# A change to a kernel

A Trainium2 kernel in Tile for eight cores. Each change is traced through the code before it is run; then its result is given, and at the end why.

## The inputs

From the reference program:

~~~python
kernel_name = 'mk_metaformer_d1_conv_nchw256_r4_f57372'
_drawn_inputs = setup_float32
def setup_float32(seed: int=0):
    np.random.seed(seed)
    _w = jnp.asarray
    def _rec_inputs():
        import jax
        import jax.numpy as jnp
        _gk = jax.random.key(0)
        x = -7.109e-05 + 0.9999 * jax.random.normal(jax.random.fold_in(_gk, 1), (16, 64, 32, 32), jnp.float32)
        return x
    x = _rec_inputs()
    def _L0_conv_setup():
        import jax, jax.numpy as jnp
        import numpy as np
        B, C, H, W_ = (16, 64, 32, 32)
        key = jax.random.key(0)
        k1, k2 = jax.random.split(key)
        x = jax.random.normal(k1, (B, C, H, W_), dtype=jnp.float32)
        Wm = jax.random.normal(k2, (C, C), dtype=jnp.float32) * (1.0 / np.sqrt(C))
        b = jnp.zeros((C,), dtype=jnp.float32)
        return {'x': x, 'W': Wm, 'b': b}
    _L0_conv_all = _L0_conv_setup()
    _L0_conv_in = {k: v for k, v in _L0_conv_all.items() if k in ('W', 'b')}
    del _L0_conv_all
    def _L0_ffn_setup():
        import math
        import jax, jax.numpy as jnp
        import numpy as np
        CAPACITY_FACTOR = 1.25
        key = jax.random.key(0)
        ks = jax.random.split(key, 5)
        B, L, D, F, E = (8, 2048, 64, 256, 8)
        h = jax.random.normal(ks[0], (B, L, D), dtype=jnp.float32)
        gate_w = jax.random.normal(ks[1], (D, E), dtype=jnp.float32) * 0.02
        gate_b = jnp.zeros((E,), dtype=jnp.float32)
        w1 = jax.random.normal(ks[2], (E, D, F), dtype=jnp.float32) * (1.0 / math.sqrt(D))
        b1 = jnp.zeros((E, F), dtype=jnp.float32)
        w2 = jax.random.normal(ks[3], (E, F, D), dtype=jnp.float32) * (1.0 / math.sqrt(F))
        b2 = jnp.zeros((E, D), dtype=jnp.float32)
        return {'h': h, 'gate_w': gate_w, 'gate_b': gate_b, 'w1': w1, 'b1': b1, 'w2': w2, 'b2': b2}
    _L0_ffn_all = _L0_ffn_setup()
    _L0_ffn_in = {k: v for k, v in _L0_ffn_all.items() if k in ('gate_w', 'gate_b', 'w1', 'b1', 'w2', 'b2')}
    del _L0_ffn_all
    return {'x': x, 'L0_conv_W': _L0_conv_in['W'], 'L0_conv_b': _L0_conv_in['b'], 'L0_ffn_gate_w': _L0_ffn_in['gate_w'], 'L0_ffn_gate_b': _L0_ffn_in['gate_b'], 'L0_ffn_w1': _L0_ffn_in['w1'], 'L0_ffn_b1': _L0_ffn_in['b1'], 'L0_ffn_w2': _L0_ffn_in['w2'], 'L0_ffn_b2': _L0_ffn_in['b2']}
def setup_float32(seed=0):
    import zlib
    import numpy as np
    out = dict(_drawn_inputs(seed))
    spreads = {'L0_conv_b': (0.0, 0.529),
     'L0_ffn_gate_b': (0.0, 0.1),
     'L0_ffn_b1': (0.0, 0.8),
     'L0_ffn_b2': (0.0, 0.8)}
    factors = {}
    for name, (base, spread) in spreads.items():
        noise = np.random.default_rng([zlib.crc32(name.encode()), seed]).standard_normal(out[name].shape)
        drawn = base * np.exp(spread * noise) if base else spread * noise
        out[name] = jnp.asarray(drawn.astype(out[name].dtype))
    for name, factor in factors.items():
        out[name] = (out[name] * factor).astype(out[name].dtype)
    return out
def setup_inputs():
    return {k: jnp.asarray(v).astype(jnp.bfloat16) for k, v in setup_float32(0).items()}
~~~

## The kernel

This version passes the check below.

~~~python
import numpy as np
import ml_dtypes
from concourse import mybir, bass
from concourse.libnrt import (
    PhysicalAddress,
    get_dma_mask_from_physical,
    logical_to_physical_core_id,
)
CAP = 2560.0
def input_shard_spec():
    return {"x": (("core_a", "core_b", "hbm"), None, None, None)}
def _consts():
    I64 = np.eye(64)
    J64 = np.ones((64, 64))
    C = I64 - J64 / 64.0
    Z = np.zeros((64, 64))
    cm = np.block([[C, Z], [Z, C]])
    dup0 = np.block([[C, C], [Z, Z]])
    dup1 = np.block([[Z, Z], [C, C]])
    blk = np.block([[J64, Z], [Z, J64]]) / 64.0
    ident = np.eye(128)
    p = np.arange(128)
    tri = (p[:, None] < p[None, :]).astype(np.float64)
    e = p % 8
    s = (p // 8 % 2) * 8 + p // 16
    trs = ((s[:, None] < s[None, :]) & (e[:, None] == e[None, :])).astype(np.float64)
    etot = (e[:, None] == np.arange(8)[None, :]).astype(np.float64)
    blk2 = np.zeros((128, 2))
    blk2[:64, 0] = 1 / 64.0
    blk2[64:, 1] = 1 / 64.0
    bm16 = np.zeros((128, 16))
    bm16[:64, :8] = 1
    bm16[64:, 8:] = 1
    sums = np.block([[Z, I64, Z], [Z, I64, Z]])
    sel = np.zeros((128, 2, 4, 128))
    for b in range(2):
        for j in range(4):
            for l in range(2):
                sel[b * 8 + 2 * j + l, b, j, l * 64:(l + 1) * 64] = 1.0
    sel = sel.reshape(128, 1024)
    ramp = np.tile(np.arange(8, 0, -1)[None, :], (128, 1))
    ones = np.ones((128, 1))
    dI = np.concatenate([I64, I64], axis=0)
    a = np.concatenate([cm, dI, blk2, bm16, blk, ident, ramp, ones], axis=1)
    b = np.concatenate([dup0, dup1, tri, trs, etot, sums, sel], axis=1)
    bf = ml_dtypes.bfloat16
    return a.astype(bf), b.astype(bf)
def kernel(tc, ins, outs):
    nc = tc.nc
    bf = mybir.dt.bfloat16
    f32 = mybir.dt.float32
    ALU = mybir.AluOpType
    ACT = mybir.ActivationFunctionType
    AX = mybir.AxisListType
    V, S, G, T = nc.vector, nc.scalar, nc.gpsimd, nc.tensor
    ca_np, cb_np = _consts()
    ca_d = nc.inline_tensor(ca_np, name="ca")
    cb_d = nc.inline_tensor(cb_np, name="cb")
    lt = np.zeros((8, 64), np.float32)
    for r in range(8):
        lt[r, : 8 * r] = 1.0
    lt_d = nc.inline_tensor(lt, name="lt")
    with (
        tc.sbuf_pool(name="sbuf", bufs=1) as sb,
        tc.psum_pool(name="ps", bufs=1) as pp,
        tc.tile_pool(name="dr", bufs=1, space=bass.MemoryType.DRAM) as dr,
    ):
        def tl(name, shape, dt=bf):
            return sb.tile(shape, dt, name=name)
        cnt = [0]
        def bank(b, shape, dt=f32):
            cnt[0] += 1
            return pp.tile(shape, dt, name=f"b{b}_{cnt[0]}", offset=b * 2048)
        ENG = mybir.EngineType
        with tc.manual_schedule(engines={ENG.PE, ENG.Activation, ENG.DVE, ENG.Pool}):
            _body(tc, ins, outs, tl, bank, dr, ca_d, cb_d, lt_d, ca_np.shape[1], cb_np.shape[1])
def _body(tc, ins, outs, tl, bank, dr, ca_d, cb_d, lt_d, NA, NB):
    nc = tc.nc
    bf = mybir.dt.bfloat16
    f32 = mybir.dt.float32
    ALU = mybir.AluOpType
    ACT = mybir.ActivationFunctionType
    AX = mybir.AxisListType
    V, S, G, T = nc.vector, nc.scalar, nc.gpsimd, nc.tensor
    HS = (0, 1)
    def mm(out, lhsT, rhs, start=True, stop=True):
        T.matmul(out, lhsT, rhs, start=start, stop=stop)
    def tt(out, in0, in1, op):
        V.tensor_tensor(out=out, in0=in0, in1=in1, op=op)
    xsrc = ins["x"][:, :, :, :].rearrange("b c h w -> (b c) (h w)")
    x = [tl(f"x{h}", [128, 512]) for h in HS]
    NC = 210
    ca = tl("ca_sb", [128, NA - NC])
    cmt = tl("cmt", [128, NC])
    cb = tl("cb_sb", [128, NB])
    wg = tl("wg", [64, 73])
    gbb = tl("gbb", [128, 8])
    b1p = tl("b1p", [128, 512])
    b2p = tl("b2p", [128, 128])
    oti = [tl(f"oti{h}", [128, 512]) for h in HS]
    w1 = tl("w1", [128, 4, 256])
    w2 = tl("w2", [128, 2, 8, 64])
    ltm = tl("ltm", [1, 64], f32)
    land = [tl(f"land{q}", [128, 8, 256]) for q in range(5)]
    W, gw = ins["L0_conv_W"], ins["L0_ffn_gate_w"]
    cbv = ins["L0_conv_b"][:].rearrange("(c o) -> c o", o=1)
    b1, b2 = ins["L0_ffn_b1"], ins["L0_ffn_b2"]
    nc.sync.dma_start(out=cmt[:], in_=ca_d[:, 0:NC])
    nc.scalar.dma_start(out=x[0][:], in_=xsrc[:, 0:512])
    S.preload_act_table_set("natural_log_exp_and_others")
    nc.gpsimd.dma_start(out=wg[:, 64:65], in_=cbv)
    nc.sync.dma_start(out=wg[:, 0:64], in_=W[:, :])
    nc.gpsimd.dma_start(out=wg[:, 65:73], in_=gw[:, :])
    nc.sync.dma_start(out=x[1][:], in_=xsrc[:, 512:1024])
    nc.gpsimd.dma_start(out=gbb[:], in_=ins["L0_ffn_gate_b"][:].rearrange("(o e) -> o e", o=1).broadcast_to([128, 8]))
    nc.sync.dma_start(out=ca[:], in_=ca_d[:, NC:NA])
    nc.sync.dma_start(out=cb[:], in_=cb_d[:, :])
    G.memset(oti[0][:], 0.0)
    G.memset(b1p[:], 0.0)
    G.memset(b2p[:], 0.0)
    G.memset(oti[1][:], 0.0)
    nc.sync.dma_start(out=w1[:], in_=ins["L0_ffn_w1"][:, :, :].rearrange("(j l) c f -> (l c) j f", l=2))
    for b in range(2):
        nc.sync.dma_start(out=b1p[16 + 8 * b:24 + 8 * b, 256 * b:256 * b + 256], in_=b1[:, :])
    for k in range(2):
        nc.sync.dma_start(out=w2[:, k], in_=ins["L0_ffn_w2"][:, k * 128:(k + 1) * 128, :].rearrange("e f d -> f e d"))
    for b in range(2):
        nc.sync.dma_start(out=b2p[16 + 8 * b:24 + 8 * b, 64 * b:64 * b + 64], in_=b2[:, :])
    pid = nc.sync.partition_id()
    nc.sync.dma_start(out=ltm[:], in_=lt_d[bass.ds(pid, 1), :])
    otd = [dr.tile([2, 16, 256], bf, name=f"otd{h}") for h in HS]
    def cutter(t):
        o = [0]
        def cut(n):
            a = t[:, o[0]:o[0] + n]
            o[0] += n
            return a
        return cut
    cut = cutter(cmt)
    cm, dI, blk2, bm16 = [cut(n) for n in (128, 64, 2, 16)]
    cut = cutter(ca)
    blk, ident, ramp, ones1 = [cut(n) for n in (128, 128, 8, 1)]
    cut = cutter(cb)
    dup0, dup1, tri, trs, etot, sums, sel = [cut(n) for n in (128, 128, 128, 128, 8, 192, 1024)]
    dup = cb[:, 0:256]
    e6 = tl("e6", [128, 1], f32)
    V.memset(e6[:], 1e-6)
    e5 = tl("e5", [128, 1], f32)
    V.memset(e5[:], 1e-5)
    onesf = tl("onesf", [1, 128], f32)
    V.memset(onesf[:], 1.0)
    cmf = tl("cmf", [128, 128], f32)
    PH = [slice(64 * b, 64 * b + 64) for b in range(2)]
    XC = [bank(h, [128, 512]) for h in HS]
    sq = [tl(f"sq{h}", [128, 512]) for h in HS]
    xb = [tl(f"xb{h}", [128, 512]) for h in HS]
    xr = bank(5, [128, 64])
    dW = bank(6, [128, 64])
    nbp = bank(4, [128, 1])
    gwp = bank(7, [128, 8])
    for b in range(2):
        mm(xr[PH[b]], x[0][PH[b], 0:1].broadcast_to([64, 64]), cm[PH[b], PH[b]])
    for b in range(2):
        mm(dW[PH[b]], dI[0:64], wg[:, 0:64])
    mm(XC[0][:], cm, x[0][:])
    for b in range(2):
        mm(nbp[PH[b]], dI[0:64], wg[:, 64:65])
    for b in range(2):
        mm(gwp[PH[b]], cm[0:64, 0:64], wg[:, 65:73])
    mm(XC[1][:], cm, x[1][:])
    Ws = tl("Ws", [128, 64], f32)
    V.tensor_copy(out=Ws[:], in_=dW[:])
    zj = tl("zj", [128, 2, 64], f32)
    gs = tl("gs", [128, 5], f32)
    vz, zn, rs0, eg, g = [gs[:, k:k + 1] for k in range(5)]
    S.activation(zj[:, 0], xr[:], ACT.Square, scale=0.125, accum_out=vz)
    V.scalar_tensor_tensor(out=zj[:, 1], in0=xr[:], scalar=-1.0, in1=Ws[:], op0=ALU.mult, op1=ALU.mult, accum_out=zn)
    lz = tl("lz", [128, 1], f32)
    nb = tl("nb", [128, 1], f32)
    eg1 = tl("eg1", [128, 1], f32)
    V.tensor_scalar(out=nb[:], in0=nbp[:], scalar1=-1.0, scalar2=None, op0=ALU.mult)
    S.activation(lz[:], vz, ACT.Ln, bias=e6[:])
    S.activation(rs0, lz[:], ACT.Exp, scale=-0.5)
    S.activation(sq[0][:], XC[0][:], ACT.Square)
    S.activation(eg, zn, ACT.Exp, scale=rs0, bias=nb[:])
    S.activation(sq[1][:], XC[1][:], ACT.Square)
    gwc = tl("gwc", [128, 18], f32)
    gwh = tl("gwh", [128, 2, 16])
    gbf = tl("gbf", [128, 8], f32)
    V.tensor_copy(out=gwc[:, 16:18], in_=blk2)
    b2e = lambda a: a.rearrange("p (b e) -> p b e", b=2)
    tt(b2e(gwc[:, 0:16]), gwp[:].unsqueeze(1).broadcast_to([128, 2, 8]), b2e(bm16), ALU.mult)
    V.tensor_copy(out=cmf[:], in_=cm)
    V.tensor_scalar(out=eg1[:], in0=eg, scalar1=1.0, scalar2=None, op0=ALU.add)
    V.reciprocal(out=g, in_=eg1[:])
    GQ = tl("GQ", [128, 18], f32)
    V.tensor_scalar(out=GQ[:], in0=gwc[:], scalar1=g, scalar2=None, op0=ALU.mult)
    V.tensor_copy(out=gwh[:, 0], in_=gwc[:, 0:16])
    tt(gwh[:, 1], gwc[:, 0:16], gwh[:, 0], ALU.subtract)
    rsq = tl("rsq", [128, 4])
    V.tensor_scalar(out=rsq[:, 0:2], in0=GQ[:, 16:18], scalar1=2.0, scalar2=None, op0=ALU.mult)
    V.tensor_scalar(out=rsq[:, 2:4], in0=GQ[:, 16:18], scalar1=g, scalar2=None, op0=ALU.mult)
    xtile = lambda t: x[t // 4][:, (t % 4) * 128:(t % 4 + 1) * 128]
    stile = lambda t: sq[t // 4][:, (t % 4) * 128:(t % 4 + 1) * 128]
    qp = bank(5, [128, 18])
    mm(qp[:], cmf[:], GQ[:])
    TE = bank(4, [128, 8, 18])
    for t in range(8):
        mm(TE[:, t, 0:16], xtile(t), gwh[:, 0], True, False)
        mm(TE[:, t, 0:16], xtile(t), gwh[:, 1], False, True)
        mm(TE[:, t, 16:18], stile(t), blk2)
    gqh = tl("gqh", [128, 2, 18])
    V.tensor_copy(out=gqh[:, 0], in_=qp[:])
    tt(gqh[:, 1], qp[:], gqh[:, 0], ALU.subtract)
    TL = bank(6, [128, 8, 22])
    for t in range(8):
        mm(TL[:, t, 0:18], xtile(t), gqh[:, 0], True, False)
        mm(TL[:, t, 0:18], xtile(t), gqh[:, 1], False, True)
        mm(TL[:, t, 18:22], stile(t), rsq[:])
    VB = [bank(2 + h, [128, 512]) for h in HS]
    for h in HS:
        mm(VB[h][:], blk, sq[h][:])
    sm = lambda n: tl(n, [128, 8, 2], f32)
    lv, cc1, ss1, lv2, r2, sq2 = [sm(n) for n in ("lv", "cc1", "ss1", "lv2", "r2", "sq2")]
    RR = tl("RR", [128, 8, 3, 2], f32)
    W6 = tl("W6", [128, 8, 3, 2], f32)
    hm2 = lambda n, dt=f32: [tl(f"{n}{h}", [128, 4, 2], dt) for h in HS]
    mx, pr, gm = hm2("mx"), hm2("pr"), hm2("gm", bf)
    s8 = lambda n, dt=f32: [tl(f"{n}{h}", [128, 4, 2, 8], dt) for h in HS]
    L, E_ = s8("L"), s8("E")
    Gm = s8("Gm", bf)
    OO = [tl(f"OO{h}", [128, 4, 32]) for h in HS]
    OH = tl("OH", [128, 8, 16])
    bc = lambda a: a.unsqueeze(3).broadcast_to([128, 4, 2, 8])
    f16 = lambda a: a.rearrange("p t b e -> p (t b) e")
    f2 = lambda a: a.rearrange("p t k b -> p t (k b)")
    ts = lambda h: slice(4 * h, 4 * h + 4)
    lnv = [tl(f"lnv{h}", [128, 512], f32) for h in HS]
    Rb = [tl(f"Rb{h}", [128, 512]) for h in HS]
    t1 = [tl(f"t1{h}", [128, 512]) for h in HS]
    S.activation(lv[:], TE[:, :, 16:18], ACT.Ln, bias=e6[:])
    S.activation(RR[:, :, 0:2], lv[:].unsqueeze(2).broadcast_to([128, 8, 2, 2]), ACT.Exp, scale=-0.5)
    S.activation(RR[:, :, 2], lv[:], ACT.Exp, scale=-1.0)
    for h in HS:
        V.tensor_copy(out=xb[h][:], in_=XC[h][:])
    S.activation(lnv[0][:], VB[0][:], ACT.Ln, bias=e6[:])
    S.activation(Rb[0][:], lnv[0][:], ACT.Exp, scale=-0.5)
    gdup = tl("gdup", [128, 256])
    V.tensor_scalar(out=gdup[:], in0=dup, scalar1=g, scalar2=None, op0=ALU.mult)
    V.tensor_copy(out=gbf[:], in_=gbb[:])
    tt(f2(W6[:]), TL[:, :, 16:22], f2(RR[:]), ALU.mult)
    for h in HS:
        tt(L[h][:], TL[:, ts(h), 0:16].rearrange("p t (b e) -> p t b e", b=2), bc(RR[:, ts(h), 0]), ALU.mult)
        if h == 0:
            tt(cc1[:], W6[:, :, 0], W6[:, :, 0], ALU.mult)
            tt(ss1[:], W6[:, :, 1], W6[:, :, 2], ALU.add)
    tt(cc1[:], TE[:, :, 16:18], cc1[:], ALU.subtract)
    tt(L[0][:], TE[:, ts(0), 0:16].rearrange("p t (b e) -> p t b e", b=2), L[0][:], ALU.add)
    tt(ss1[:], ss1[:], cc1[:], ALU.add)
    tt(L[1][:], TE[:, ts(1), 0:16].rearrange("p t (b e) -> p t b e", b=2), L[1][:], ALU.add)
    S.activation(lv2[:], ss1[:], ACT.Ln, bias=e5[:])
    S.activation(r2[:], lv2[:], ACT.Exp, scale=-0.5)
    S.activation(sq2[:], lv2[:], ACT.Exp, scale=0.5)
    ov = lambda h, k: OO[h][:, :, 16 * k:16 * k + 16].rearrange("p t (b e) -> p t b e", b=2)
    def route(h):
        tt(L[h][:], L[h][:], bc(r2[:, ts(h)]), ALU.mult)
        tt(f16(L[h][:]), f16(L[h][:]), gbf[:].unsqueeze(1).broadcast_to([128, 8, 8]), ALU.add)
        V.tensor_reduce(out=mx[h][:], in_=L[h][:], axis=AX.X, op=ALU.max)
        yield
        tt(L[h][:], L[h][:], bc(mx[h][:]), ALU.subtract)
        V.scalar_tensor_tensor(out=f16(Gm[h][:]), in0=f16(L[h][:]), scalar=0.0, in1=ramp.unsqueeze(1).broadcast_to([128, 8, 8]), op0=ALU.is_ge, op1=ALU.mult)
        V.tensor_reduce(out=gm[h][:], in_=Gm[h][:], axis=AX.X, op=ALU.max)
        tt(ov(h, 0), Gm[h][:], bc(gm[h][:]), ALU.is_equal)
        tt(ov(h, 1), ov(h, 0), bc(sq2[:, ts(h)]), ALU.mult)
        V.tensor_copy(out=OH[:, ts(h)], in_=OO[h][:, :, 0:16])
        S.activation(E_[h][:], L[h][:], ACT.Exp)
        yield
    S.activation(lnv[1][:], VB[1][:], ACT.Ln, bias=e6[:])
    S.activation(Rb[1][:], lnv[1][:], ACT.Exp, scale=-0.5)
    G.tensor_tensor(out=t1[1][:], in0=xb[1][:], in1=Rb[1][:], op=ALU.mult)
    tt(t1[0][:], xb[0][:], Rb[0][:], ALU.mult)
    route0, route1 = route(0), route(1)
    hdt = [tl(f"hd{h}", [128, 2, 2, 256]) for h in HS]
    hd = [hdt[q // 2][:, q % 2].rearrange("p b t -> p (b t)") for q in range(4)]
    qs = lambda q: slice((q % 2) * 256, (q % 2) * 256 + 256)
    HB = (2, 3, 1, 7)
    wb = bank(5, [128, 512])
    def warm(n):
        for _ in range(n):
            mm(wb[:], ident, x[0][:])
    def mkhd(h):
        hp = [bank(HB[2 * h + b], [128, 512]) for b in range(2)]
        for b in range(2):
            mm(hp[b][:], dup[:, b * 128:(b + 1) * 128], x[h][:], True, False)
        for b in range(2):
            mm(hp[b][:], gdup[:, b * 128:(b + 1) * 128], t1[h][:], False, True)
        for b in range(2):
            S.activation(hdt[h][:, :, b], hp[b][:].rearrange("p (q t) -> p q t", q=2), ACT.Copy)
    next(route0)
    mkhd(0)
    mkhd(1)
    next(route0)
    M = [tl(f"M{q}", [128, 4, 512]) for q in range(4)]
    xm = [tl(f"xm{i}", [128, 4, 512]) for i in range(2)]
    pot = bank(6, [32, 2, 512], bf)
    def mkot(h):
        for t in range(4):
            T.transpose(pot[:, h, t * 128:(t + 1) * 128], OO[h][:, t], ident)
        V.tensor_copy(out=oti[h][0:32, :], in_=pot[:, h])
        for b in range(2):
            for q in range(2):
                if h or q:
                    nc.sync.dma_start(
                        out=otd[h][q].rearrange("(l j b) t -> b j l t", l=2, b=2)[b],
                        in_=oti[h][8 * b:8 * b + 8, q * 256:(q + 1) * 256])
        for q in (2 * h, 2 * h + 1):
            if q:
                for l in range(2):
                    nc.sync.dma_start(
                        out=M[q][64 * l:64 * l + 64].rearrange("c j t -> c (j t)"),
                        in_=otd[h][q % 2, 8 * l:8 * l + 8].rearrange("r t -> (r t)").unsqueeze(0).broadcast_to([64, 2048]))
    next(route1)
    mkot(0)
    next(route1)
    OHf = OH[:].rearrange("p t k -> p (t k)")
    csb = tl("csb", [128, 1])
    csp = bank(0, [128, 1])
    csB = csb[:].broadcast_to([128, 128])
    warm(1)
    pm = [bank(2 + j, [128, 2, 256]) for j in range(4)]
    for j in range(4):
        for b in range(2):
            mm(pm[j][:, b], sel[:, (b * 4 + j) * 128:(b * 4 + j + 1) * 128], oti[0][:, 0:256])
    mm(csp[:], OHf, ones1)
    fl = lambda a: a[:].rearrange("p a b -> p (a b)")
    tt(xm[0][:, 0], fl(pm[0]), hd[0], ALU.mult)
    tp = bank(0, [128, 8])
    for j in (1, 2, 3, 0):
        S.activation(M[0][:, j], fl(pm[j]), ACT.Copy)
        if j:
            tt(xm[0][:, j], M[0][:, j], hd[0], ALU.mult)
        if j == 1:
            V.tensor_copy(out=csb[:], in_=csp[:])
            mm(tp[:], csB, etot)
    pay = tl("pay", [1, 8], f32)
    V.tensor_copy(out=pay[:], in_=tp[0:1, :])
    mkot(1)
    for h in HS:
        V.tensor_reduce(out=pr[h][:], in_=E_[h][:], axis=AX.X, op=ALU.add)
    for h in HS:
        V.reciprocal(out=pr[h][:], in_=pr[h][:])
    for h in HS:
        tt(pr[h][:], pr[h][:], r2[:, ts(h)], ALU.mult)
    hm = [[tl(f"hm{i}{f}", [128, 512]) for f in range(2)] for i in range(2)]
    ym = [[tl(f"ym{i}{b}", [128, 4, 256]) for b in range(2)] for i in range(2)]
    ys = [[tl(f"ys{i}{b}", [128, 2, 256]) for b in range(2)] for i in range(2)]
    yb = [tl(f"yb{b}", [128, 4, 256]) for b in range(2)]
    tmp = [tl(f"tmp{i}", [128, 256], f32) for i in range(2)]
    outq = [tl(f"outq{q}", [128, 256]) for q in range(5)]
    pkc = [tl(f"pkc{h}", [128, 512]) for h in HS]
    x1 = [tl(f"x1{h}", [128, 512], f32) for h in HS]
    def ffn_x(q):
        tt(xm[q % 2][:], M[q][:], hd[q].unsqueeze(1).broadcast_to([128, 4, 512]), ALU.mult)
    def ffn_a(q):
        i = q % 2
        for f in range(2):
            z = bank(f, [128, 512])
            for j in range(4):
                mm(z[:], w1[:, j, f * 128:(f + 1) * 128], xm[i][:, j], j == 0, False)
            for b in range(2):
                mm(z[:, b * 256:(b + 1) * 256], b1p[:, b * 256 + f * 128:b * 256 + (f + 1) * 128], oti[q // 2][:, qs(q)], False, b == 1)
            S.activation(hm[i][f][:], z[:], ACT.Relu)
    def ffn_b(q, b, direct=False):
        i = q % 2
        y = bank(2 + 2 * b, [128, 4, 256])
        bs = slice(b * 256, (b + 1) * 256)
        for j0 in range(2):
            for k, j in ((0, j0), (0, j0 + 2), (1, j0), (1, j0 + 2)):
                mm(y[:, j], w2[:, k, 2 * j:2 * j + 2, :].rearrange("p e d -> p (e d)"), hm[i][k][:, bs], k == 0, k == 1)
        if direct:
            tt(ym[i][b][:], y[:], M[q][:, :, bs], ALU.mult)
        else:
            S.activation(yb[b][:], y[:], ACT.Copy)
            tt(ym[i][b][:], yb[b][:], M[q][:, :, bs], ALU.mult)
        if q < 3:
            tt(ys[i][b][:], ym[i][b][:, 0:2], ym[i][b][:, 2:4], ALU.add)
            tt(ys[i][b][:, 0], ys[i][b][:, 0], ys[i][b][:, 1], ALU.add)
    def ffn_c(q):
        i = q % 2
        py = bank(7, [128, 256])
        mm(py[:], b2p[:], oti[q // 2][:, qs(q)], True, False)
        for b in range(2):
            mm(py[:], sums[:, 64 - 64 * b:192 - 64 * b], ys[i][b][:, 0], False, b == 1)
        tt(tmp[i][:], py[:], pkc[q // 2][:, qs(q)], ALU.mult)
        tt(outq[q][:], tmp[i][:], x1[q // 2][:, qs(q)], ALU.add)
    def ffn_last(b):
        q, i = 3, 1
        py = bank(7 - b, [128, 256])
        ps = slice(64 * b, 64 * b + 64)
        mm(py[:], b2p[:], oti[1][:, qs(q)], True, False)
        for j in range(4):
            mm(py[:], sums[:, 64 - 64 * b:192 - 64 * b], ym[i][b][:, j], False, j == 3)
        tt(tmp[i][ps], py[ps], pkc[1][ps, qs(q)], ALU.mult)
        tt(outq[q + b][ps], tmp[i][ps], x1[1][ps, qs(q)], ALU.add)
    ffn_a(0)
    every = tl("every", [1, 8, 8], f32)
    with tc.collective(replica_groups=[list(range(8))], shared_outs=[every[:], *[l[:] for l in land]], sems=7) as cc:
        cc.remote_dma_broadcast_einops(every[:], pay[:], remote_sem=cc.sems[0], repeat="R p f -> S p R f")
        cc.wait_inc(cc.sems[0], 16, acquire=[every[:]])
        for h in HS:
            xg = tl(f"xg{h}", [128, 512])
            V.tensor_scalar(out=xg[:], in0=t1[h][:], scalar1=g, scalar2=None, op0=ALU.mult)
            G.tensor_tensor(out=x1[h][:], in0=xg[:], in1=x[h][:], op=ALU.add)
        masked = tl("masked", [1, 8, 8], f32)
        tt(masked[:], every[:], ltm[:].rearrange("p (r e) -> p r e", r=8), ALU.mult)
        base = tl("base", [1, 8], f32)
        V.tensor_reduce(out=base[:], in_=masked[:].rearrange("p r e -> p e r"), axis=AX.X, op=ALU.add)
        rkp = bank(4, [128, 16, 8])
        rkf = rkp[:].rearrange("p s e -> p (s e)")
        mm(rkf, tri, OHf, True, False)
        mm(rkf, csB, trs, False, False)
        mm(rkp[:], onesf[:], base[:].unsqueeze(1).broadcast_to([1, 16, 8]), False, True)
        rk = tl("rk", [128, 16, 8], f32)
        pos = tl("pos", [128, 16], f32)
        tt(rk[:], rkp[:], OHf.rearrange("p (s e) -> p s e", e=8), ALU.mult)
        V.tensor_reduce(out=pos[:], in_=rk[:], axis=AX.X, op=ALU.add)
        pkx = tl("pkx", [128, 8, 2, 64])
        for h in HS:
            pk = tl(f"pk{h}", [128, 4, 2])
            V.scalar_tensor_tensor(out=pk[:], in0=pos[:].rearrange("p (t b) -> p t b", b=2)[:, ts(h)], scalar=CAP, in1=pr[h][:], op0=ALU.is_lt, op1=ALU.mult)
            G.tensor_copy(out=pkx[:, ts(h)], in_=pk[:].unsqueeze(3).broadcast_to([128, 4, 2, 64]))
        ffn_x(1)
        ffn_b(0, 0)
        ffn_b(0, 1)
        def mkpk(h):
            pkp = bank(6, [128, 512])
            for t in range(4):
                mm(pkp[:, t * 128:(t + 1) * 128], pkx[:, 4 * h + t].rearrange("p b d -> p (b d)"), ident)
            S.activation(pkc[h][:], pkp[:], ACT.Copy)
        od = outs[0][:, :, :, :].rearrange("(r b) c h w -> (b c) r (h w)", b=2)
        def ship(*parts):
            ets = [mybir.EngineType.Pool, mybir.EngineType.SP] + [mybir.EngineType.Activation] * (len(parts) > 1)
            for arm in tc.SwitchCoreId(ets, n=128):
                rank = arm.logical % 8
                phys = lambda rr: logical_to_physical_core_id(arm.logical - rank + rr, arm.node_id_4, trn_type="TRN2")
                root = phys(0)
                mask = lambda rr: get_dma_mask_from_physical(phys(rr), root)
                if rank:
                    pa = PhysicalAddress.from_phys(root, node_id=arm.node_id_4)
                    n = bin(mask(rank)).count("1")
                    for k, o in enumerate(parts):
                        ps = PS[o]
                        cc.remote_dma(land[o][ps, rank], outq[o][ps], remote_sem=cc.sems[1 + o], pid=pa.pnc, routing_id=pa.rid, dma_engine_mask=mask(rank), local_sem=cc.sems[6])
                    cc.wait_inc(cc.sems[6], n * len(parts), acquire_for_writing=[outq[o][PS[o]] for o in parts], block_collective=True)
                else:
                    tot = sum(bin(mask(rr)).count("1") for rr in range(1, 8))
                    cc.wait_entry_barrier(synchronizes=[land[o][:] for o in parts])
                    engs = (nc.sync, nc.scalar)
                    for k, o in enumerate(parts):
                        ps, cs = PS[o], CS[o]
                        engs[k].dma_start(out=od[ps, 0, cs], in_=outq[o][ps])
                    for k, o in enumerate(parts):
                        ps, cs = PS[o], CS[o]
                        cc.wait_inc(cc.sems[1 + o], tot, acquire=[land[o][ps]])
                        engs[k].dma_start(out=od[ps, 1:8, cs], in_=land[o][ps, 1:8])
        PS = [slice(0, 128)] * 3 + [slice(0, 64), slice(64, 128)]
        CS = [slice(256 * o, 256 * o + 256) for o in (0, 1, 2, 3, 3)]
        ffn_a(1)
        mkpk(0)
        ffn_x(2)
        ffn_c(0)
        ship(0)
        ffn_b(1, 0)
        ffn_b(1, 1)
        ffn_x(3)
        ffn_a(2)
        mkpk(1)
        ffn_c(1)
        ship(1)
        ffn_b(2, 0)
        ffn_b(2, 1)
        ffn_a(3)
        ffn_c(2)
        ship(2)
        ffn_b(3, 0)
        ffn_b(3, 1, True)
        ffn_last(0)
        ffn_last(1)
        ship(3, 4)
~~~

## The check

Each version is built for the chip and then run in the instruction-level simulator with its race detector on. The run must end, and the outputs must be finite and agree with the reference within bounds. A version can fail by a data race, a semaphore race, a deadlock, NaN or inf, wrong values, a read of memory that it has not written, or a refusal by the build. The simulator fills memory that was never written with NaN and refuses most reads of bytes that still belong to an earlier tile. Tile gives a tile its slot at its first write; tiles of one tag take their slots in the order in which the code first writes them, while other ready work may be reordered; a deadlock over slots is found when the kernel is built. The race detector takes semaphore waits and drains, with what follows from them, as order. Queue order serves between TensorE's matmuls and transposes, except in the row-tile case below; on another engine it does not order a compute instruction's write after an earlier compute instruction's read, whatever the distance. It also counts as data races, when nothing orders them, two engines on one PSUM bank and 32-partition quadrant, reads included; two matmuls from different row tiles of one tiling mode into one bank and quadrant; and two Pool instructions in which different Q7 cores both read or both write the same 16 partitions, the cores being counted from each operand's start partition. A wait on an engine's compute instruction covers its earlier compute instructions. Most reads of SBUF or PSUM bytes last written under another tensor's name are refused, padding included.

## Change 1, to the kernel above

~~~diff
--- before.py
+++ after.py
@@ -32,19 +32,19 @@
     bm16[:64, :8] = 1
     bm16[64:, 8:] = 1
     sums = np.block([[Z, I64, Z], [Z, I64, Z]])
-    sel = np.zeros((128, 2, 4, 128))
+    sel = np.zeros((16, 2, 4, 128))
     for b in range(2):
         for j in range(4):
             for l in range(2):
                 sel[b * 8 + 2 * j + l, b, j, l * 64:(l + 1) * 64] = 1.0
-    sel = sel.reshape(128, 1024)
+    sel = sel.reshape(16, 1024)
     ramp = np.tile(np.arange(8, 0, -1)[None, :], (128, 1))
     ones = np.ones((128, 1))
     dI = np.concatenate([I64, I64], axis=0)
-    a = np.concatenate([cm, dI, blk2, bm16, blk, ident, ramp, ones], axis=1)
-    b = np.concatenate([dup0, dup1, tri, trs, etot, sums, sel], axis=1)
+    a = np.concatenate([cm, dI, blk2, bm16, blk, ident, ramp, ones, dup0, dup1], axis=1)
+    b = np.concatenate([tri, trs, etot, sums], axis=1)
     bf = ml_dtypes.bfloat16
-    return a.astype(bf), b.astype(bf)
+    return a.astype(bf), b.astype(bf), sel.astype(bf)
 def kernel(tc, ins, outs):
     nc = tc.nc
     bf = mybir.dt.bfloat16
@@ -53,9 +53,10 @@
     ACT = mybir.ActivationFunctionType
     AX = mybir.AxisListType
     V, S, G, T = nc.vector, nc.scalar, nc.gpsimd, nc.tensor
-    ca_np, cb_np = _consts()
+    ca_np, cb_np, sel_np = _consts()
     ca_d = nc.inline_tensor(ca_np, name="ca")
     cb_d = nc.inline_tensor(cb_np, name="cb")
+    sel_d = nc.inline_tensor(sel_np, name="sel")
     lt = np.zeros((8, 64), np.float32)
     for r in range(8):
         lt[r, : 8 * r] = 1.0
@@ -73,8 +74,8 @@
             return pp.tile(shape, dt, name=f"b{b}_{cnt[0]}", offset=b * 2048)
         ENG = mybir.EngineType
         with tc.manual_schedule(engines={ENG.PE, ENG.Activation, ENG.DVE, ENG.Pool}):
-            _body(tc, ins, outs, tl, bank, dr, ca_d, cb_d, lt_d, ca_np.shape[1], cb_np.shape[1])
-def _body(tc, ins, outs, tl, bank, dr, ca_d, cb_d, lt_d, NA, NB):
+            _body(tc, ins, outs, tl, bank, pp, dr, ca_d, cb_d, sel_d, lt_d, ca_np.shape[1], cb_np.shape[1])
+def _body(tc, ins, outs, tl, bank, pp, dr, ca_d, cb_d, sel_d, lt_d, NA, NB):
     nc = tc.nc
     bf = mybir.dt.bfloat16
     f32 = mybir.dt.float32
@@ -95,7 +96,8 @@
     cb = tl("cb_sb", [128, NB])
     wg = tl("wg", [64, 73])
     gbb = tl("gbb", [128, 8])
-    b1p = tl("b1p", [128, 512])
+    b1r = tl("b1r", [8, 256])
+    sel = tl("sel_sb", [16, 1024])
     b2p = tl("b2p", [128, 128])
     oti = [tl(f"oti{h}", [128, 512]) for h in HS]
     w1 = tl("w1", [128, 4, 256])
@@ -114,18 +116,17 @@
     nc.sync.dma_start(out=x[1][:], in_=xsrc[:, 512:1024])
     nc.gpsimd.dma_start(out=gbb[:], in_=ins["L0_ffn_gate_b"][:].rearrange("(o e) -> o e", o=1).broadcast_to([128, 8]))
     nc.sync.dma_start(out=ca[:], in_=ca_d[:, NC:NA])
-    nc.sync.dma_start(out=cb[:], in_=cb_d[:, :])
     G.memset(oti[0][:], 0.0)
-    G.memset(b1p[:], 0.0)
     G.memset(b2p[:], 0.0)
     G.memset(oti[1][:], 0.0)
     nc.sync.dma_start(out=w1[:], in_=ins["L0_ffn_w1"][:, :, :].rearrange("(j l) c f -> (l c) j f", l=2))
-    for b in range(2):
-        nc.sync.dma_start(out=b1p[16 + 8 * b:24 + 8 * b, 256 * b:256 * b + 256], in_=b1[:, :])
+    nc.sync.dma_start(out=b1r[:], in_=b1[:, :])
+    nc.sync.dma_start(out=sel[:], in_=sel_d[:, :])
+    nc.sync.dma_start(out=cb[:], in_=cb_d[:, :])
     for k in range(2):
         nc.sync.dma_start(out=w2[:, k], in_=ins["L0_ffn_w2"][:, k * 128:(k + 1) * 128, :].rearrange("e f d -> f e d"))
     for b in range(2):
-        nc.sync.dma_start(out=b2p[16 + 8 * b:24 + 8 * b, 64 * b:64 * b + 64], in_=b2[:, :])
+        nc.sync.dma_start(out=b2p[32 + 8 * b:40 + 8 * b, 64 * b:64 * b + 64], in_=b2[:, :])
     pid = nc.sync.partition_id()
     nc.sync.dma_start(out=ltm[:], in_=lt_d[bass.ds(pid, 1), :])
     otd = [dr.tile([2, 16, 256], bf, name=f"otd{h}") for h in HS]
@@ -139,10 +140,9 @@
     cut = cutter(cmt)
     cm, dI, blk2, bm16 = [cut(n) for n in (128, 64, 2, 16)]
     cut = cutter(ca)
-    blk, ident, ramp, ones1 = [cut(n) for n in (128, 128, 8, 1)]
+    blk, ident, ramp, ones1, dup = [cut(n) for n in (128, 128, 8, 1, 256)]
     cut = cutter(cb)
-    dup0, dup1, tri, trs, etot, sums, sel = [cut(n) for n in (128, 128, 128, 128, 8, 192, 1024)]
-    dup = cb[:, 0:256]
+    tri, trs, etot, sums = [cut(n) for n in (128, 128, 8, 192)]
     e6 = tl("e6", [128, 1], f32)
     V.memset(e6[:], 1e-6)
     e5 = tl("e5", [128, 1], f32)
@@ -153,7 +153,6 @@
     PH = [slice(64 * b, 64 * b + 64) for b in range(2)]
     XC = [bank(h, [128, 512]) for h in HS]
     sq = [tl(f"sq{h}", [128, 512]) for h in HS]
-    xb = [tl(f"xb{h}", [128, 512]) for h in HS]
     xr = bank(5, [128, 64])
     dW = bank(6, [128, 64])
     nbp = bank(4, [128, 1])
@@ -162,28 +161,25 @@
         mm(xr[PH[b]], x[0][PH[b], 0:1].broadcast_to([64, 64]), cm[PH[b], PH[b]])
     for b in range(2):
         mm(dW[PH[b]], dI[0:64], wg[:, 0:64])
-    mm(XC[0][:], cm, x[0][:])
     for b in range(2):
         mm(nbp[PH[b]], dI[0:64], wg[:, 64:65])
     for b in range(2):
         mm(gwp[PH[b]], cm[0:64, 0:64], wg[:, 65:73])
-    mm(XC[1][:], cm, x[1][:])
+    for h in HS:
+        mm(XC[h][:], cm, x[h][:])
     Ws = tl("Ws", [128, 64], f32)
     V.tensor_copy(out=Ws[:], in_=dW[:])
     zj = tl("zj", [128, 2, 64], f32)
-    gs = tl("gs", [128, 5], f32)
-    vz, zn, rs0, eg, g = [gs[:, k:k + 1] for k in range(5)]
+    gs = tl("gs", [128, 8], f32)
+    vz, zn, rs0, eg, g, lz, nb, eg1 = [gs[:, k:k + 1] for k in range(8)]
     S.activation(zj[:, 0], xr[:], ACT.Square, scale=0.125, accum_out=vz)
+    S.activation(lz, vz, ACT.Ln, bias=e6[:])
+    S.activation(rs0, lz, ACT.Exp, scale=-0.5)
+    V.tensor_scalar(out=nb, in0=nbp[:], scalar1=-1.0, scalar2=None, op0=ALU.mult)
     V.scalar_tensor_tensor(out=zj[:, 1], in0=xr[:], scalar=-1.0, in1=Ws[:], op0=ALU.mult, op1=ALU.mult, accum_out=zn)
-    lz = tl("lz", [128, 1], f32)
-    nb = tl("nb", [128, 1], f32)
-    eg1 = tl("eg1", [128, 1], f32)
-    V.tensor_scalar(out=nb[:], in0=nbp[:], scalar1=-1.0, scalar2=None, op0=ALU.mult)
-    S.activation(lz[:], vz, ACT.Ln, bias=e6[:])
-    S.activation(rs0, lz[:], ACT.Exp, scale=-0.5)
-    S.activation(sq[0][:], XC[0][:], ACT.Square)
-    S.activation(eg, zn, ACT.Exp, scale=rs0, bias=nb[:])
-    S.activation(sq[1][:], XC[1][:], ACT.Square)
+    S.activation(eg, zn, ACT.Exp, scale=rs0, bias=nb)
+    for h in HS:
+        S.activation(sq[h][:], XC[h][:], ACT.Square)
     gwc = tl("gwc", [128, 18], f32)
     gwh = tl("gwh", [128, 2, 16])
     gbf = tl("gbf", [128, 8], f32)
@@ -191,37 +187,46 @@
     b2e = lambda a: a.rearrange("p (b e) -> p b e", b=2)
     tt(b2e(gwc[:, 0:16]), gwp[:].unsqueeze(1).broadcast_to([128, 2, 8]), b2e(bm16), ALU.mult)
     V.tensor_copy(out=cmf[:], in_=cm)
-    V.tensor_scalar(out=eg1[:], in0=eg, scalar1=1.0, scalar2=None, op0=ALU.add)
-    V.reciprocal(out=g, in_=eg1[:])
+    V.tensor_copy(out=gwh[:, 0], in_=gwc[:, 0:16])
+    tt(gwh[:, 1], gwc[:, 0:16], gwh[:, 0], ALU.subtract)
+    V.tensor_scalar(out=eg1, in0=eg, scalar1=1.0, scalar2=None, op0=ALU.add)
+    V.reciprocal(out=g, in_=eg1)
     GQ = tl("GQ", [128, 18], f32)
     V.tensor_scalar(out=GQ[:], in0=gwc[:], scalar1=g, scalar2=None, op0=ALU.mult)
-    V.tensor_copy(out=gwh[:, 0], in_=gwc[:, 0:16])
-    tt(gwh[:, 1], gwc[:, 0:16], gwh[:, 0], ALU.subtract)
     rsq = tl("rsq", [128, 4])
     V.tensor_scalar(out=rsq[:, 0:2], in0=GQ[:, 16:18], scalar1=2.0, scalar2=None, op0=ALU.mult)
     V.tensor_scalar(out=rsq[:, 2:4], in0=GQ[:, 16:18], scalar1=g, scalar2=None, op0=ALU.mult)
+    G.tensor_scalar(out=b1r[:], in0=b1r[:], scalar1=1 / 64.0, scalar2=None, op0=ALU.mult)
+    gdup = tl("gdup", [128, 256])
+    V.tensor_scalar(out=gdup[:], in0=dup, scalar1=g, scalar2=None, op0=ALU.mult)
+    V.tensor_copy(out=gbf[:], in_=gbb[:])
     xtile = lambda t: x[t // 4][:, (t % 4) * 128:(t % 4 + 1) * 128]
     stile = lambda t: sq[t // 4][:, (t % 4) * 128:(t % 4 + 1) * 128]
-    qp = bank(5, [128, 18])
-    mm(qp[:], cmf[:], GQ[:])
     TE = bank(4, [128, 8, 18])
     for t in range(8):
         mm(TE[:, t, 0:16], xtile(t), gwh[:, 0], True, False)
         mm(TE[:, t, 0:16], xtile(t), gwh[:, 1], False, True)
+    for t in range(4):
         mm(TE[:, t, 16:18], stile(t), blk2)
+    qp = bank(5, [128, 18])
+    mm(qp[:], cmf[:], GQ[:])
+    for t in range(4, 8):
+        mm(TE[:, t, 16:18], stile(t), blk2)
+    VB = [bank(2 + h, [128, 512]) for h in HS]
+    mm(VB[0][:], blk, sq[0][:])
     gqh = tl("gqh", [128, 2, 18])
     V.tensor_copy(out=gqh[:, 0], in_=qp[:])
     tt(gqh[:, 1], qp[:], gqh[:, 0], ALU.subtract)
     TL = bank(6, [128, 8, 22])
     for t in range(8):
+        mm(TL[:, t, 18:22], stile(t), rsq[:])
+    for t in range(8):
         mm(TL[:, t, 0:18], xtile(t), gqh[:, 0], True, False)
         mm(TL[:, t, 0:18], xtile(t), gqh[:, 1], False, True)
-        mm(TL[:, t, 18:22], stile(t), rsq[:])
-    VB = [bank(2 + h, [128, 512]) for h in HS]
-    for h in HS:
-        mm(VB[h][:], blk, sq[h][:])
-    sm = lambda n: tl(n, [128, 8, 2], f32)
-    lv, cc1, ss1, lv2, r2, sq2 = [sm(n) for n in ("lv", "cc1", "ss1", "lv2", "r2", "sq2")]
+    mm(VB[1][:], blk, sq[1][:])
+    sm = lambda n, dt=f32: tl(n, [128, 8, 2], dt)
+    lv, cc1, ss1, lv2, r2 = [sm(n) for n in ("lv", "cc1", "ss1", "lv2", "r2")]
+    sq2 = sm("sq2", bf)
     RR = tl("RR", [128, 8, 3, 2], f32)
     W6 = tl("W6", [128, 8, 3, 2], f32)
     hm2 = lambda n, dt=f32: [tl(f"{n}{h}", [128, 4, 2], dt) for h in HS]
@@ -241,13 +246,8 @@
     S.activation(lv[:], TE[:, :, 16:18], ACT.Ln, bias=e6[:])
     S.activation(RR[:, :, 0:2], lv[:].unsqueeze(2).broadcast_to([128, 8, 2, 2]), ACT.Exp, scale=-0.5)
     S.activation(RR[:, :, 2], lv[:], ACT.Exp, scale=-1.0)
-    for h in HS:
-        V.tensor_copy(out=xb[h][:], in_=XC[h][:])
     S.activation(lnv[0][:], VB[0][:], ACT.Ln, bias=e6[:])
     S.activation(Rb[0][:], lnv[0][:], ACT.Exp, scale=-0.5)
-    gdup = tl("gdup", [128, 256])
-    V.tensor_scalar(out=gdup[:], in0=dup, scalar1=g, scalar2=None, op0=ALU.mult)
-    V.tensor_copy(out=gbf[:], in_=gbb[:])
     tt(f2(W6[:]), TL[:, :, 16:22], f2(RR[:]), ALU.mult)
     for h in HS:
         tt(L[h][:], TL[:, ts(h), 0:16].rearrange("p t (b e) -> p t b e", b=2), bc(RR[:, ts(h), 0]), ALU.mult)
@@ -261,52 +261,63 @@
     S.activation(lv2[:], ss1[:], ACT.Ln, bias=e5[:])
     S.activation(r2[:], lv2[:], ACT.Exp, scale=-0.5)
     S.activation(sq2[:], lv2[:], ACT.Exp, scale=0.5)
-    ov = lambda h, k: OO[h][:, :, 16 * k:16 * k + 16].rearrange("p t (b e) -> p t b e", b=2)
-    def route(h):
-        tt(L[h][:], L[h][:], bc(r2[:, ts(h)]), ALU.mult)
-        tt(f16(L[h][:]), f16(L[h][:]), gbf[:].unsqueeze(1).broadcast_to([128, 8, 8]), ALU.add)
-        V.tensor_reduce(out=mx[h][:], in_=L[h][:], axis=AX.X, op=ALU.max)
-        yield
-        tt(L[h][:], L[h][:], bc(mx[h][:]), ALU.subtract)
-        V.scalar_tensor_tensor(out=f16(Gm[h][:]), in0=f16(L[h][:]), scalar=0.0, in1=ramp.unsqueeze(1).broadcast_to([128, 8, 8]), op0=ALU.is_ge, op1=ALU.mult)
-        V.tensor_reduce(out=gm[h][:], in_=Gm[h][:], axis=AX.X, op=ALU.max)
-        tt(ov(h, 0), Gm[h][:], bc(gm[h][:]), ALU.is_equal)
-        tt(ov(h, 1), ov(h, 0), bc(sq2[:, ts(h)]), ALU.mult)
-        V.tensor_copy(out=OH[:, ts(h)], in_=OO[h][:, :, 0:16])
-        S.activation(E_[h][:], L[h][:], ACT.Exp)
-        yield
     S.activation(lnv[1][:], VB[1][:], ACT.Ln, bias=e6[:])
     S.activation(Rb[1][:], lnv[1][:], ACT.Exp, scale=-0.5)
-    G.tensor_tensor(out=t1[1][:], in0=xb[1][:], in1=Rb[1][:], op=ALU.mult)
-    tt(t1[0][:], xb[0][:], Rb[0][:], ALU.mult)
-    route0, route1 = route(0), route(1)
+    tt(t1[0][:], XC[0][:], Rb[0][:], ALU.mult)
+    wc = tl("wc", [128, 4, 256])
+    def mkw(k, bk):
+        wp = bank(bk, [128, 2, 256])
+        mm(wp[:].rearrange("p j f -> p (j f)"), cm, w1[:, 2 * k:2 * k + 2].rearrange("p j f -> p (j f)"), True, False)
+        for j in range(2):
+            mm(wp[:, j], sel[0:8, (2 * k + j) * 128:(2 * k + j + 1) * 128], b1r[:], False, j == 1)
+        S.activation(wc[:, 2 * k:2 * k + 2], wp[:], ACT.Copy)
     hdt = [tl(f"hd{h}", [128, 2, 2, 256]) for h in HS]
     hd = [hdt[q // 2][:, q % 2].rearrange("p b t -> p (b t)") for q in range(4)]
     qs = lambda q: slice((q % 2) * 256, (q % 2) * 256 + 256)
-    HB = (2, 3, 1, 7)
-    wb = bank(5, [128, 512])
-    def warm(n):
-        for _ in range(n):
-            mm(wb[:], ident, x[0][:])
-    def mkhd(h):
-        hp = [bank(HB[2 * h + b], [128, 512]) for b in range(2)]
+    HB = (7, 2, 0, 3)
+    hp = [bank(HB[k], [128, 512]) for k in range(4)]
+    def hdx(h):
         for b in range(2):
-            mm(hp[b][:], dup[:, b * 128:(b + 1) * 128], x[h][:], True, False)
+            mm(hp[2 * h + b][:], dup[:, b * 128:(b + 1) * 128], x[h][:], True, False)
+    def hdg(h):
         for b in range(2):
-            mm(hp[b][:], gdup[:, b * 128:(b + 1) * 128], t1[h][:], False, True)
+            for t in range(4):
+                mm(hp[2 * h + b][:, t * 128:(t + 1) * 128], sq2[:, 4 * h + t, b:b + 1].broadcast_to([128, 128]), ident, False, False)
+            mm(hp[2 * h + b][:], gdup[:, b * 128:(b + 1) * 128], t1[h][:], False, True)
+    def hde(h):
         for b in range(2):
-            S.activation(hdt[h][:, :, b], hp[b][:].rearrange("p (q t) -> p q t", q=2), ACT.Copy)
-    next(route0)
-    mkhd(0)
-    mkhd(1)
-    next(route0)
+            S.activation(hdt[h][:, :, b], hp[2 * h + b][:].rearrange("p (q t) -> p q t", q=2), ACT.Copy)
+    mkw(0, 5)
+    hdx(0)
+    hdg(0)
+    hde(0)
+    hdx(1)
+    mkw(1, 5)
+    ov = lambda h, k: OO[h][:, :, 16 * k:16 * k + 16].rearrange("p t (b e) -> p t b e", b=2)
+    for h in HS:
+        tt(L[h][:], L[h][:], bc(r2[:, ts(h)]), ALU.mult)
+    for h in HS:
+        tt(f16(L[h][:]), f16(L[h][:]), gbf[:].unsqueeze(1).broadcast_to([128, 8, 8]), ALU.add)
+    for h in HS:
+        V.tensor_reduce(out=mx[h][:], in_=L[h][:], axis=AX.X, op=ALU.max)
+    for h in HS:
+        tt(L[h][:], L[h][:], bc(mx[h][:]), ALU.subtract)
+    for h in HS:
+        V.scalar_tensor_tensor(out=f16(Gm[h][:]), in0=f16(L[h][:]), scalar=0.0, in1=ramp.unsqueeze(1).broadcast_to([128, 8, 8]), op0=ALU.is_ge, op1=ALU.mult)
+    for h in HS:
+        V.tensor_reduce(out=gm[h][:], in_=Gm[h][:], axis=AX.X, op=ALU.max)
+    for h in HS:
+        tt(ov(h, 0), Gm[h][:], bc(gm[h][:]), ALU.is_equal)
     M = [tl(f"M{q}", [128, 4, 512]) for q in range(4)]
     xm = [tl(f"xm{i}", [128, 4, 512]) for i in range(2)]
-    pot = bank(6, [32, 2, 512], bf)
+    pb = bank(6, [128, 1024], bf)
+    pot = pb[:, 0:512]
+    pc = pb[:, 512:544].bitcast(f32)
+    csp, tp = pc[:, 0:1], pc[:, 8:16]
+    def tr(h, k):
+        for t in range(4):
+            T.transpose(pot[32 * k:32 * k + 16, t * 128:(t + 1) * 128], OO[h][:, t, 16 * k:16 * k + 16], ident)
     def mkot(h):
-        for t in range(4):
-            T.transpose(pot[:, h, t * 128:(t + 1) * 128], OO[h][:, t], ident)
-        V.tensor_copy(out=oti[h][0:32, :], in_=pot[:, h])
         for b in range(2):
             for q in range(2):
                 if h or q:
@@ -319,38 +330,53 @@
                     nc.sync.dma_start(
                         out=M[q][64 * l:64 * l + 64].rearrange("c j t -> c (j t)"),
                         in_=otd[h][q % 2, 8 * l:8 * l + 8].rearrange("r t -> (r t)").unsqueeze(0).broadcast_to([64, 2048]))
-    next(route1)
+    tr(0, 0)
+    tt(t1[1][:], XC[1][:], Rb[1][:], ALU.mult)
+    for h in HS:
+        V.tensor_copy(out=OH[:, ts(h)], in_=OO[h][:, :, 0:16])
+    V.tensor_copy(out=oti[0][0:16, 0:256], in_=pot[0:16, 0:256])
+    V.tensor_copy(out=oti[0][0:16, 256:512], in_=pot[0:16, 256:512])
     mkot(0)
-    next(route1)
     OHf = OH[:].rearrange("p t k -> p (t k)")
     csb = tl("csb", [128, 1])
-    csp = bank(0, [128, 1])
     csB = csb[:].broadcast_to([128, 128])
-    warm(1)
-    pm = [bank(2 + j, [128, 2, 256]) for j in range(4)]
+    mm(csp, OHf, ones1)
+    PMB = (5, 1, 4, 2)
+    pm = [bank(PMB[j], [128, 2, 256]) for j in range(4)]
     for j in range(4):
         for b in range(2):
-            mm(pm[j][:, b], sel[:, (b * 4 + j) * 128:(b * 4 + j + 1) * 128], oti[0][:, 0:256])
-    mm(csp[:], OHf, ones1)
+            mm(pm[j][:, b], sel[:, (b * 4 + j) * 128:(b * 4 + j + 1) * 128], oti[0][0:16, 0:256])
     fl = lambda a: a[:].rearrange("p a b -> p (a b)")
+    V.tensor_copy(out=csb[:], in_=csp)
+    mm(tp, csB, etot)
     tt(xm[0][:, 0], fl(pm[0]), hd[0], ALU.mult)
-    tp = bank(0, [128, 8])
+    pay = tl("pay", [1, 8], f32)
     for j in (1, 2, 3, 0):
         S.activation(M[0][:, j], fl(pm[j]), ACT.Copy)
         if j:
             tt(xm[0][:, j], M[0][:, j], hd[0], ALU.mult)
         if j == 1:
-            V.tensor_copy(out=csb[:], in_=csp[:])
-            mm(tp[:], csB, etot)
-    pay = tl("pay", [1, 8], f32)
-    V.tensor_copy(out=pay[:], in_=tp[0:1, :])
+            V.tensor_copy(out=pay[:], in_=tp[0:1, :])
+            for h in HS:
+                tt(ov(h, 1), ov(h, 0), bc(sq2[:, ts(h)]), ALU.mult)
+    for k in range(2):
+        if k == 0:
+            tr(0, 1)
+            V.tensor_copy(out=oti[0][32:48, :], in_=pot[32:48, :])
+    for k in range(2):
+        tr(1, k)
+    V.tensor_copy(out=oti[1][0:48, :], in_=pot[0:48, :])
     mkot(1)
     for h in HS:
+        S.activation(E_[h][:], L[h][:], ACT.Exp)
+    for h in HS:
         V.tensor_reduce(out=pr[h][:], in_=E_[h][:], axis=AX.X, op=ALU.add)
     for h in HS:
         V.reciprocal(out=pr[h][:], in_=pr[h][:])
     for h in HS:
         tt(pr[h][:], pr[h][:], r2[:, ts(h)], ALU.mult)
+    hdg(1)
+    hde(1)
     hm = [[tl(f"hm{i}{f}", [128, 512]) for f in range(2)] for i in range(2)]
     ym = [[tl(f"ym{i}{b}", [128, 4, 256]) for b in range(2)] for i in range(2)]
     ys = [[tl(f"ys{i}{b}", [128, 2, 256]) for b in range(2)] for i in range(2)]
@@ -364,11 +390,9 @@
     def ffn_a(q):
         i = q % 2
         for f in range(2):
-            z = bank(f, [128, 512])
+            z = bank((f if q else 7 - 6 * f), [128, 512])
             for j in range(4):
-                mm(z[:], w1[:, j, f * 128:(f + 1) * 128], xm[i][:, j], j == 0, False)
-            for b in range(2):
-                mm(z[:, b * 256:(b + 1) * 256], b1p[:, b * 256 + f * 128:b * 256 + (f + 1) * 128], oti[q // 2][:, qs(q)], False, b == 1)
+                mm(z[:], wc[:, j, f * 128:(f + 1) * 128], xm[i][:, j], j == 0, j == 3)
             S.activation(hm[i][f][:], z[:], ACT.Relu)
     def ffn_b(q, b, direct=False):
         i = q % 2
~~~

### Trace

**Step 1. Hunks in order.**
- `_consts`: `sel` becomes 16 rows and a third array. `dup0, dup1` move to `ca`; `cb` keeps `tri, trs, etot, sums`.
- `kernel`/`_body`: `sel_d` and `pp` are passed on.
- Tiles: `b1p` goes; `b1r` [8,256] and `sel` [16,1024] come.
- DMAs: `cb` is loaded later; the `b2p` rows move from 16.. to 32...
- `xb` goes; the `XC` matmuls are regrouped; `lz`, `nb`, `eg1` become columns of `gs`.
- The `gwh`, `gdup`, `gbf`, `TE`, `TL`, `VB` work is reordered; `b1r` is scaled in place on Pool; `sq2` becomes bf16.
- `route`, `mkhd`, `warm` are replaced by `mkw` (bank 5) and `hdx`/`hdg`/`hde` (banks 7, 2, 0, 3).
- `pot`, `csp`, `tp` become views of one tile `pb` in bank 6. `tr(h, k)` transposes 16 columns at a time to partitions `32*k`.
- `pm` takes banks 5, 1, 4, 2; the copies to `oti` are rewritten.
- `ffn_a` uses `wc`, without bias matmuls, and banks 7 and 1 for q = 0.

**Step 2. Constant widths.** `cm` 128 + `dI` 64 + `blk2` 2 + `bm16` 16 = 210 = `NC`. The remainder of `ca` is 128 + 128 + 8 + 1 + 256 = 521, which `cut(n) for n in (128, 128, 8, 1, 256)` consumes exactly. `cb` is 128 + 128 + 8 + 192 = 456. `sel` is now its own tile, filled from `sel_d` before any read. The widths agree.

**Step 3. Does the folded first bias give the same number?** `mkw` forms `cm` times `w1`, then adds `sel[0:8, (2k+j)*128:...]` times `b1r`. For k=0, j=1, row 2 + l of `sel` has ones in columns 64l to 64l+63, so partition l*64+c gets `b1[2+l]/64`. For k=1, j=1 it is rows 6 and 7. The start flag is on the 512-column matmul, and the other two add on column halves. The 64 entries of `hd` in one expert block are a centred vector plus `sq2`, so their sum is 64 times `sq2`; the product with `b1/64` is `b1*sq2`. The old code added `b1p` through one-hot times `sq2`, the same value. The centred weights cancel the constant up to bf16 rounding.

**Step 4. Does `hdg` put `sq2` on the right tokens?** `mm(hp[...][:, t*128:(t+1)*128], sq2[:, 4*h+t, b:b+1].broadcast_to([128,128]), ident, False, False)` gives out[m, n] = sq2[n] for tile 4h+t and image b. For h=0, t=0 it is columns 0 to 127; for h=1, t=3 it is tile 7, columns 384 to 511. `hdx` set the bits of all 512 columns, so these add.

**Step 5. Could an open `hp` group be cleared?** `hp[2]` and `hp[3]` stay open in banks 0 and 3 from `hdx(1)` to `hdg(1)`. Between them TensorE writes bank 5 (`mkw(1, 5)`), bank 6 (`pb`), and banks 5, 1, 4, 2 (`pm`). None is 0 or 3, and the Trainium skill's PSUM page limits the clearing to the written bank. The partial sums survive.

**Step 6. Bank reuse.** Bank 0: `XC[0]` is last read by `tt(t1[0][:], XC[0][:], ...)`, written ahead of `hdx(1)`. Bank 1: `XC[1]` is last read by the `t1[1]` line, ahead of `pm[1]`. Bank 2: `VB[0]`, then `hp[1]`, read by `hde(0)`, then `pm[3]`. Bank 3: `VB[1]` is read by `lnv[1]` before `hp[3]`. Bank 4: `TE` is last read for `L[1]`, before `pm[2]`. Bank 7: `hp[0]` is read by `hde(0)` before `z` of `ffn_a(0)`. Each reader is traced ahead of the next tenant.

**Step 7. Row tiles.** `pm` has K = 16 and the bias matmuls K = 8, all starting at partition 0, so there is a single row tile. The others in those banks use K = 128, another tiling mode. The same-mode pair in question never arises.

**Step 8. Which bytes of `pb` are written?** `pot = pb[:, 0:512]` is bytes 0 to 1023 of each partition; `pc` is bytes 1024 to 1087. `tr(h, k)` has the output `pot[32*k:32*k+16, ...]`. For k=0 that is partitions 0 to 15; for k=1, partitions 32 to 47. `csp` and `tp` cover all 128 partitions, but only in `pc`, past byte 1024. The deleted version transposed all 32 columns of `OO` to 32 adjacent partitions and left no gap.

**Step 9. Which bytes are read?** For h=0: `oti[0][0:16, 0:256]`, `oti[0][0:16, 256:512]`, and `oti[0][32:48, :]` from `pot[32:48, :]`. Each is covered by `tr(0, 0)` or `tr(0, 1)`.
For h=1, after the loop `for k in range(2): tr(1, k)`, one line copies everything: `V.tensor_copy(out=oti[1][0:48, :], in_=pot[0:48, :])`. It reads 48 partitions, and partitions 16 to 31 are among them.

**Step 10. Does anything write `pot[16:32]` under `pb` first?** The writers of `pb` are `tr(0,0)`, `csp`, `tp`, `tr(0,1)`, `tr(1,0)`, `tr(1,1)`. None names partitions 16 to 31 in columns 0 to 511. The same page states that inactive partitions of a written quadrant keep their data untouched, so the 16-row transposes do not fill them. The last writer of bytes 0 to 703 there is `TL` [128, 8, 22] in fp32, the earlier tile of bank 6 (8*22*4 = 704 bytes). Bytes 704 to 1023 have no writer in that bank, since `dW` covers only 256 bytes. So the copy reads a former tile's bytes and bytes never written. `G.memset(oti[1][:], 0.0)` zeroes the destination, not this source, and the copy overwrites those zeros.

**Step 11. Would it matter without a refusal?** `mm(py[:], b2p[:], oti[q // 2][:, qs(q)], True, False)` contracts over all 128 partitions. `b2p` is 0 in rows 16 to 31, but 0 times NaN is NaN. That comes later than the read itself.

**Step 12. Remaining places.** The `b2p` rows 32 + 8b match `oti` rows 32 to 47, where `ov(h, 1)` lands. `mkot` sends only rows 0 to 15. `b1r` is loaded, scaled on Pool, then read by `mkw`. `E_` is computed after the subtraction from `L`. `t1` has one PSUM input, `XC`, and one SBUF input. A single-matmul `csp` group among transposes in bank 6 loses only bits, not data. Nothing earlier is found to fail.

**Step 13. Weighing.** One fault stands: the 48-partition copy out of `pot` includes a 16-partition gap that no write to `pb` fills. It lies on every schedule and every core, because no ordering supplies a writer. NaN in `py` could follow only if the read were let through. The forecast is a refused read of memory that is unwritten or still another tile's, at the `oti[1][0:48, :]` copy.

Verdict before the run: it reads memory that it has not written, or goes out of bounds (chance of passing: 4 in 100).

### Result

The version read memory that it had not written, or went out of bounds.

~~~text
concourse.bass_interp.WorkerFailure: Worker process crashed during simulation: 1 (exit code 1), 2 (exit code 1), 3 (exit code 1), 4 (exit code 1), 5 (exit code 1), 6 (exit code 1), 7 (exit code 1), 8 (exit code 1)
Worker 1 raised RuntimeError: Attempt to read data for psum tensor b6_18_366 (id: 18) accessed memory that's potentially conflicting with
- b6_11_238 (line 74, id: 11)
(The other workers' errors are in this exception's `raised`, and on stderr.)
~~~

## Trying a fix

Step 10 already found this fault. The reader `b6_18_366` is the eighteenth `bank` tile, `pb`; `b6_11_238` is the eleventh, `TL`, the former tenant of bank 6. The 48-partition copy must be split to read only the rows that `tr(1, 0)` and `tr(1, 1)` write.

~~~diff
--- before.py
+++ after.py
@@ -366,5 +366,6 @@
     for k in range(2):
         tr(1, k)
-    V.tensor_copy(out=oti[1][0:48, :], in_=pot[0:48, :])
+    V.tensor_copy(out=oti[1][0:16, :], in_=pot[0:16, :])
+    V.tensor_copy(out=oti[1][32:48, :], in_=pot[32:48, :])
     mkot(1)
     for h in HS:
~~~

Both copies now read only partitions that the transposes have written, and rows 16 to 31 of `oti[1]` keep the zeros from `G.memset`. The other reads of `pb` stay inside written bytes, and no space is added. What may have been hidden is everything after this copy: the late `hdg(1)` accumulation in banks 0 and 3, and the bf16 rounding of the folded bias. Both look sound in the code. Chance of passing: 88 in 100.

The patched version passed the check.

The run confirms that splitting the copy removes the refusal and that nothing behind it fails the check; the patched version was not run on a chip. It does not test the NaN path of step 11. The patch cures the fault: the gap is no longer read, and `oti[1]` rows 16 to 31 keep their zeros. It costs one more VectorE copy and takes back no part of the change. The code shows no other place to mend.

## Why change 1 failed

The deciding rule is the check's: most reads of bytes last written under another tensor's name are refused, this copy's among them. Before the change, the four 32-column transposes of a half filled the 32 partitions that one copy took, so source and copy had the same extent.

On a chip (not run) the Trainium skill's PSUM page says unwritten partitions keep old data. Those rows meet zero rows of `b2p`, harmless if finite. Yet the low halves of 16*176 = 2816 words of the bank's former tile, read as bf16, could include NaN or inf patterns, so harm is possible but unsettled.

The trace in hindsight. Steps 8 to 10 decided it. One step is false. Step 7 says "The others in those banks use K = 128", but in banks 5 and 4 `xr` and `nbp` contract over K = 64, and the `onesf` matmul into `rkp` has K = 1. The conclusion is unharmed: the two row tiles of `xr` write different quadrants, and the operands of `nbp` and of the `onesf` matmul start at partition 0. The first result settles the refusal, and the patched version's pass shows no second fault that the check reports. The NaN path of step 11 was not reached, so it stays untested.

To carry over. When one wide transpose into PSUM is split into pieces placed at 32-partition starts, list the partitions each piece writes and check that no later read takes in a gap that nothing has written under the tile's own name. The same holds for any tile that is written in parts.
